# A change to a kernel

A Trainium2 kernel in raw Bass for eight cores. Each change is traced through the code before it is run; then its result is given, and at the end why.

## The inputs

From the reference program:

~~~python
kernel_name = 'mk_prb_d1_jaxref_1024_c22093'
def setup_inputs(seed: int = 0):
    np.random.seed(seed)
    _w = jnp.asarray
    def _L0_attn_setup():
        import jax, jax.numpy as jnp
        import numpy as np
        BSZ, T, DM, N = (8, 4096, 1024, 64)
        LN_EPS = 1e-05
        key = jax.random.key(seed)
        ks = jax.random.split(key, 7)
        return {'x': jax.random.normal(ks[0], (BSZ, T, DM), jnp.float32), 'log_A': jax.random.normal(ks[1], (DM, N), jnp.float32) * 0.01 - 4.0, 'B_param': jax.random.normal(ks[2], (DM, N), jnp.float32) * 0.01, 'C_param': jax.random.normal(ks[3], (DM, N), jnp.float32) * 0.01, 'D_param': jnp.ones((DM,), jnp.float32), 'log_dt': jax.random.normal(ks[4], (DM,), jnp.float32) * 0.01 - 4.0, 'ln_gamma': jnp.ones((DM,), jnp.float32), 'ln_beta': jnp.zeros((DM,), jnp.float32), 'W_out': jax.random.normal(ks[5], (DM, DM), jnp.float32) / np.sqrt(DM).astype(np.float32), 'b_out': jnp.zeros((DM,), jnp.float32)}
    _L0_attn_in = _L0_attn_setup()
    def _L0_ffn_setup():
        import jax, jax.numpy as jnp
        import numpy as np
        EMB = 1024
        FF = 4 * EMB
        def _ternary(w):
            scale = jnp.maximum(jnp.mean(jnp.abs(w)), 1e-08)
            w_t = jnp.clip(jnp.round(w / scale), -1.0, 1.0)
            return w + jax.lax.stop_gradient(w_t - w)
        key = jax.random.key(seed)
        kx, k1, k2, kb1, kb2 = jax.random.split(key, 5)
        x = jax.random.normal(kx, (4, 2048, EMB), dtype=jnp.float32)
        lim1 = 1.0 / np.sqrt(EMB)
        lim2 = 1.0 / np.sqrt(FF)
        W1 = jax.random.uniform(k1, (FF, EMB), jnp.float32, -lim1, lim1)
        b1 = jax.random.uniform(kb1, (FF,), jnp.float32, -lim1, lim1)
        W2 = jax.random.uniform(k2, (EMB, FF), jnp.float32, -lim2, lim2)
        b2 = jax.random.uniform(kb2, (EMB,), jnp.float32, -lim2, lim2)
        return {'x': x, 'W1': W1, 'b1': b1, 'W2': W2, 'b2': b2}
    _L0_ffn_in = _L0_ffn_setup()
    _d = {
        "L0_attn_x": _L0_attn_in["x"],
        "L0_attn_log_A": _L0_attn_in["log_A"],
        "L0_attn_B_param": _L0_attn_in["B_param"],
        "L0_attn_C_param": _L0_attn_in["C_param"],
        "L0_attn_D_param": _L0_attn_in["D_param"],
        "L0_attn_log_dt": _L0_attn_in["log_dt"],
        "L0_attn_ln_gamma": _L0_attn_in["ln_gamma"],
        "L0_attn_ln_beta": _L0_attn_in["ln_beta"],
        "L0_attn_W_out": _L0_attn_in["W_out"],
        "L0_attn_b_out": _L0_attn_in["b_out"],
        "L0_ffn_W1": _L0_ffn_in["W1"],
        "L0_ffn_b1": _L0_ffn_in["b1"],
        "L0_ffn_W2": _L0_ffn_in["W2"],
        "L0_ffn_b2": _L0_ffn_in["b2"],
    }
    _x0 = _d["L0_attn_x"]
    _d["L0_attn_x"] = jax.random.normal(jax.random.fold_in(jax.random.key(seed), 1), (8, 2048, 1024), dtype=_x0.dtype)
    del _x0
    return _d
~~~

## The kernel

This version passes the check below. Parts that the changes do not touch are left out, as marked.

~~~python
import math
import numpy as np
from contextlib import ExitStack
import concourse.bass as bass
import concourse.mybir as mybir
from concourse.bass_utils import run_bass_kernel_spmd
F32 = mybir.dt.float32
BF16 = mybir.dt.bfloat16
FP8 = mybir.dt.float8e4
U8 = mybir.dt.uint8
U32 = mybir.dt.uint32
AF = mybir.ActivationFunctionType
ALU = mybir.AluOpType
AX = mybir.AxisListType
T, D, NS, L, M, FF = 2048, 1024, 64, 128, 16, 4096
NU = 4
KX = 5
NKX = KX + 1
PAIRS = [(k, j) for k in range(NKX) for j in range(k + 1)]
NR = len(PAIRS)
NV = NR + NKX + 1
RW = 64
LAM0 = math.exp(-8.0)
TSn = 2048.0
EPS = 1e-5
NB, BT, NF, NP = 4, 512, 32, 16
ONE8, MINUS8 = 56.0, 184.0
NRES = 7
W1_ORDER = [7, 8, 9, 0, 10, 11, 1, 12, 13, 2, 14, 3, 4, 15, 5, 6]
W1_RANK = {p: i for i, p in enumerate(W1_ORDER)}
STREAM_SLOT = {7: 2, 8: 1, 9: 0, 10: 2, 11: 1, 12: 0, 13: 1, 14: 0, 15: 0}
STREAM_PREV = {10: 7, 11: 8, 12: 9, 13: 11, 14: 12, 15: 14}
STREAM_USE = {p: sum(1 for q in STREAM_SLOT if q < p and STREAM_SLOT[q] == STREAM_SLOT[p])
              for p in STREAM_SLOT}
NMR = 2 * NKX
CW = (NKX + 1) * NMR
RWID = 3 * 512 + 3 * 128
K_ORDER = [0, 1, NU] + list(range(2, NU))
BC_ORDER = [NU] + list(range(NU))
CUTS = [slice(0, 512), slice(512, 1024)]
RES_ORDER = [0, 1, 2, 3] + [e for q in range(2, M // 2) for e in (2 * q + 1, 2 * q)]
PRODUCTS = ["m1", "m5", "m2", "m6", "m3", "m4", "m7"]
NQ = M // 2
N_TOT2 = 74
W2_ORDER = list(range(3, NP)) + [0, 1, 2]
def _host_constants():
# ... lines 47 to 71 left out
    cC = np.zeros((128, CW))
    for hf in range(2):
        for k in range(NKX):
            cC[64 * hf:64 * hf + 64, k * NMR + 2 * k + hf] = 1.0
    cC[0:NMR, NKX * NMR:] = np.eye(NMR)
    cS = np.zeros((2 * NU, 2 * NU * 128))
    for r in range(2 * NU):
        cS[r, r * 128:(r + 1) * 128] = 1.0
    c["cS"] = cS.astype(np.float32)
    c["cC"] = cC.astype(np.float32)
    c["cID"] = np.eye(128, dtype=np.float32)
    return c
def build_nc():
    nc = bass.Bass("TRN2", target_bir_lowering=False)
    def din(name, shape):
        return nc.dram_tensor(name, shape, F32, kind="ExternalInput")
# ... lines 88 to 95 left out
    b2 = din("b2", [D])
    cP_in = din("cP", [128, (NU + 1) * 128])
    cQ_in = din("cQ", [128, M * NR])
    cWE_in = din("cWE", [NV, M * 128])
    cC_in = din("cC", [128, CW])
    cS_in = din("cS", [2 * NU, 2 * NU * 128])
    cID_in = din("cID", [128, 128])
    out_t = nc.dram_tensor("out", [T, D], F32, kind="ExternalOutput")
    scr_yw = nc.dram_tensor("scr_yw", [T, D], F32)
    cur = [16512]
    def place(size):
        at = cur[0]
        cur[0] = at + (size + 31) // 32 * 32
        assert cur[0] <= 229344, cur[0]
        return at
    def at(name, cols, dt, offset):
        return nc.alloc_sbuf_tensor_at(name, [128, cols], dt, offset=offset)
    a_W1Q = place(32768)
    a_W2Q = place(32768)
    a_H0 = place(32768)
    a_H1 = place(32768)
# ... lines 117 to 123 left out
    w1qw = w1q8[:, :].bitcast(U32)
    w2q8 = at("w2q8", NF * 1024, FP8, a_W2Q)
    w2qu = w2q8[:, :].bitcast(U8)
    w2qw = w2q8[:, :].bitcast(U32)
# ... lines 128 to 130 left out
    res1 = [at(f"res1_{i}", 2048, F32, a_W1Q + 8192 * (i + 1)) for i in range(3)]
    kr = [at(f"kr{i}", 2048, F32, a_W2Q + 8192 * i) for i in range(4)]
    rw = [at("rwA", 2048, F32, a_W1Q), at("rwB", 2048, F32, a_XT + 24576),
          at("rwC", 2048, F32, a_XT + 16384)]
    g2 = [at(f"g2_{i}", 2048, F32, (a_H2 if i < 4 else a_H1) + 8192 * (i % 4))
          for i in range(8)]
    p2 = [at("p2_0", 2048, F32, a_XT), at("p2_1", 2048, F32, a_R),
          at("p2_2", 2048, F32, a_XT + 8192)]
    u = [[at(f"u{i}_{k}", D, BF16, a_H0 + 10240 * i + 2048 * k) for k in range(NU + 1)]
         for i in range(2)]
    xn = [at(f"xn{i}", D, BF16, a_H0 + 20480 + 2048 * i) for i in range(4)]
    yT = [at(f"yT{i}", D, BF16, a_H0 + 28672 + 2048 * i) for i in range(2)]
    woT = at("woT", 8 * 1024, BF16, a_H1)
    gm = [at(f"gm{k}", D, BF16, a_H1 + 16384 + 2048 * k) for k in range(NU + 1)]
    VTs = [at(f"VTs{i}", 512, BF16, a_H1 + 26624 + 1024 * i) for i in range(2)]
    Va = [at(f"Va{i}", 8 * RW, BF16, a_H1 + 28672 + 1024 * i) for i in range(2)]
    S = at("S", 8 * NR, F32, a_H1 + 30720)
    mst = at("mst", 8 * NR, F32, a_H1 + 31392)
    cQs = [at(f"cQsb{i}", NR, BF16, a_H1 + 32064 + 64 * i) for i in range(2)]
    gx = [at(f"gx{i}", 1024, F32, a_H2 + 4096 * i) for i in range(4)]
    yws = [at(f"yws{i}", D, F32, a_H2 + 16384 + 4096 * i) for i in range(2)]
    PF = at("PF", (NU + 1) * 128, F32, a_H2 + 28672)
    wv = [at("wv0", M * 128, BF16, a_H2 + 24576), at("wv1", M * 128, BF16, a_R)]
    PP = [at(f"PP{i}", (NU + 1) * 128, BF16, a_R + 4096 + 1280 * i) for i in range(2)]
    cQ = at("cQs", M * NR, F32, a_R + 6656)
    lA = at("lA_s", 512, F32, a_W2Q)
    lBC = at("lBC_s", 1024, F32, a_W2Q + 2048)
    lB, lC = lBC[:, 0:512], lBC[:, 512:1024]
    dte = at("dte", 512, F32, a_W2Q + 6144)
    lG = at("lG", 512, F32, a_W2Q + 8192)
    mrow = at("mrow", 512, F32, a_W2Q + 10240)
    rD = at("rD", 512, BF16, a_XT + 4096)
    selb = at("selb", 256, BF16, a_XT + 5120)
    wk = [at(f"wk{k}", 512, F32, a_W2Q + 12288 + 2048 * k) for k in range(NKX)]
    sel8 = at("sel8", 2 * NU * 128, BF16, a_W2Q + 24576)
    mrg = at("mrg", 512, BF16, a_W2Q + 26624)
    gh = at("gh", 512, F32, a_XT + 2048)
    rows = at("rows", RWID, F32, a_XT + 6144)
    cC = at("cCs", CW, F32, a_XT + 14336)
    slot_at = [a_R, a_R + 4096, a_H0, a_H0 + 4096]
    xr = [at(f"xr{i}", D, F32, slot_at[i]) for i in range(4)]
    bo_bc = at("bo_bc", D, F32, a_MB)
    b2_bc = at("b2_bc", D, F32, a_R)
    bs = [at("bs0", 16 * 512, FP8, a_XT + 16384), at("bs1", 16 * 512, FP8, a_XT),
          at("bs2", 16 * 512, FP8, a_XT + 8192)]
    fold = [at(f"fold{i}", 512, F32, a_XT + 28672 + 2048 * i) for i in range(2)]
    as_ = [at("as0", 16 * 128, BF16, a_R), at("as1", 16 * 128, BF16, a_R + 4096),
           at("as2", 16 * 128, BF16, a_XT + 24576)]
    w2h = w2q8.ap().rearrange("p (i j n d) -> p j n i d", i=16, j=2, n=2, d=512)
    h0t = h[0].ap().rearrange("p (k i j t) -> p k j i t", k=4, i=16, j=2, t=128)
    def h_block(e, f):
        b, tk = e // 4, e % 4
        if b == 0:
            return h[0][:, tk * 4096 + f * 128:tk * 4096 + (f + 1) * 128]
        return h[b][:, f * BT + tk * 128:f * BT + (tk + 1) * 128]
    def h_half(e, j):
        b, tk = e // 4, e % 4
        if b == 0:
            return h0t[:, tk, j, :, :]
        return h[b].ap().rearrange("p (i j k t) -> p k j i t", i=16, j=2, k=4, t=128)[:, tk, j, :, :]
    def halves_of(t_, width):
        return t_.ap().rearrange("p (i d) -> p i d", d=width)
    def a_sum_at(q):
        if q == 0:
            return [halves_of(t_, 128) for t_ in as_]
        return [halves_of(as_[2], 128), h_half(1, 0), h_half(1, 1)]
    def slot_of(e):
        return e % 4
    def slot_use(e):
        return e // 4 + 1
# ... lines 201 to 204 left out
    def small(name, cols, dt=F32):
        return at(name, cols, dt, place(cols * (2 if dt == BF16 else 4)))
    cst = small("cst", 4)
    bns = small("bns", M * 12)
# ... lines 209 to 228 left out
    pX = nc.alloc_psum_tensor("pX", [128, 1024], F32)
    pQ = nc.alloc_psum_tensor("pQ", [128, 1024], F32)
    pY = nc.alloc_psum_tensor("pY", [128, 1024], F32)
    pW = nc.alloc_psum_tensor("pW", [128, 1024], F32)
    ptile = [pQ, pY, pW, pX]
    pA = [t_[:, hf * 512:(hf + 1) * 512] for t_ in ptile for hf in range(2)]
    pO = [pX if i == M - 1 else pW for i in range(M)]
    xbank = [pX[:, 0:512].bitcast(BF16), pX[:, 512:1024].bitcast(BF16)]
    vbank = pQ[:, 512:1024].bitcast(BF16)
    st = ExitStack()
    def sem(name):
        return st.enter_context(nc.semaphore(name))
    def quad_banks(q):
        t0, t1 = (pW, pX) if q % 2 == 1 else (pQ, pY)
        return {"a": t0[:, 0:512], "b": t0[:, 512:1024],
                "c": t1[:, 0:512], "d": t1[:, 512:1024]}
    def products_done(q, name):
        return 7 * q + PRODUCTS.index(name) + 1
    def bc_row(t, off, n=128, width=D):
        return bass.AP(t, off, [[0, n], [1, width]])
    with st:
# ... lines 250 to 252 left out
        d_abc = sem("d_abc")
# ... lines 254 to 276 left out
        d_sel = sem("d_sel")
        s_mrg = sem("s_mrg")
        s_bc = sem("s_bc")
        s_gm = sem("s_gm")
        s_mrow = sem("s_mrow")
        s_mev = sem("s_mev")
# ... lines 283 to 320 left out
        with nc.Block() as blk:
            @blk.sync
            def _(sy):
                sy.dma_start(rows[0:2, :], rows_in.ap()).then_inc(d_rows, 16)
                sy.dma_start(lA[:, :], abc_in.ap()[:, 0:512]).then_inc(d_lA, 16)
                sy.dma_start(lBC[:, :], abc_in.ap()[:, 512:1536]).then_inc(d_abc, 16)
                sy.wait_ge(d_lA, 16)
                for c in range(4):
                    sy.dma_start(gx[c][:, :],
                                 x_in.ap()[c * 128:(c + 1) * 128, :]).then_inc(d_x[c], 16)
                def load_x(c):
                    sy.wait_ge(s_xn, c - 3)
                    sy.dma_start(gx[c % 4][:, :],
                                 x_in.ap()[c * 128:(c + 1) * 128, :]).then_inc(d_xl[c % 4], 16)
                def load_w1_sum(p):
                    src = w1_in.ap()[p, :, :]
                    if p < 3:
                        sy.dma_start(res1[p][:, :], src).then_inc(d_res1[p], 16)
                    elif p < NRES:
                        if p == 3:
                            sy.wait_ge(s_mom, 1)
                            sy.wait_ge(s_bc, NU + 1)
                        sy.dma_start(kr[p - 3][:, :], src).then_inc(d_kr[p - 3], 16)
                    else:
                        sl = STREAM_SLOT[p]
                        if p in STREAM_PREV:
                            sy.wait_ge(s_ab1, W1_RANK[STREAM_PREV[p]] + 1)
                        sy.dma_start(rw[sl][:, :], src).then_inc(d_rw[sl], 16)
                load_x(4)
                load_x(5)
# ... lines 351 to 355 left out
                def load_w1_again(n):
# ... lines 357 to 365 left out
                    elif n < 8:
                        sy.wait_ge(s_wout, M)
                    else:
                        sy.wait_ge(s_q1, NRES + 1)
                    sy.dma_start(g2[n % 8][:, :],
                                 w1_in.ap()[NRES + n, :, :]).then_inc(d_g2[n % 8], 16)
                def load_w2_sum(i):
                    if i < 4:
                        sy.wait_ge(s_q1, 3 + i + 1)
                    else:
                        sy.wait_ge(s_ab2, i - 3)
                    sy.dma_start(kr[i % 4][:, :],
                                 w2_in.ap()[W2_ORDER[i], :, :]).then_inc(d_kr[i % 4], 16)
                def load_w2(n):
                    if n == 0:
                        sy.wait_ge(s_mm1, NF)
                    elif n == 1:
                        sy.wait_ge(s_ssm, M)
                    elif n == 2:
                        sy.wait_ge(s_mm1, 2 * NF)
                    else:
                        sy.wait_ge(s_q2, n + 1)
                    sy.dma_start(p2[n % 3][:, :], w2_in.ap()[3 + n, :, :]).then_inc(d_p2[n % 3], 16)
# ... lines 389 to 399 left out
                def load_xr(e):
                    i = slot_of(e)
                    sy.dma_start(xr[i][:, :],
                                 x_in.ap()[e * 128:(e + 1) * 128, :]).then_inc(d_xy[i], 16)
                def store(e):
                    i = slot_of(e)
                    sy.dma_start(out_t.ap()[e * 128:(e + 1) * 128, :],
                                 xr[i][:, :]).then_inc(d_out[i], 16)
                def wait_store(e):
                    sy.wait_ge(d_out[slot_of(e)], 16 * slot_use(e))
# ... lines 410 to 420 left out
                    sy.wait_ge(s_ep, 4 * q + 4)
                    store(2 * q)
                    if q + 2 < NQ:
                        wait_store(2 * q + 1)
                        load_xr(2 * q + 5)
                        wait_store(2 * q)
                        load_xr(2 * q + 4)
                sl = slice((M - 2) * 128, (M - 1) * 128)
                i = slot_of(M - 2)
                sy.wait_ge(s_ep, 4 * NQ - 3)
                sy.dma_start(out_t.ap()[sl, 512:1024], xr[i][:, 512:1024]).then_inc(d_out[i], 16)
                sy.wait_ge(s_ep, 4 * NQ - 1)
                store(M - 1)
                sy.wait_ge(s_ep, 4 * NQ)
                sy.dma_start(out_t.ap()[sl, 0:512], xr[i][:, 0:512]).then_inc(d_out[i], 16)
                for e in range(M - 4, M):
                    sy.wait_ge(d_out[slot_of(e)],
                               16 * (slot_use(e) + (1 if e == M - 2 else 0)))
            @blk.gpsimd
            def _(gp):
                gp.memset(wv[0][:, :], 0.0)
                gp.memset(wv[1][:, :], 0.0)
                gp.memset(Va[0][:, :], 0.0)
                gp.memset(Va[1][:, :], 0.0).then_inc(s_zero, 1)
                gp.dma_start(cID[:, :], cID_in.ap()).then_inc(d_cid, 16)
                gp.dma_start(sel8[0:2 * NU, :], cS_in.ap()).then_inc(d_sel, 16)
                gp.dma_start(cQ[:, :], cQ_in.ap()).then_inc(d_tab, 16)
                gp.dma_start(PF[:, :], cP_in.ap()).then_inc(d_tab, 16)
                gp.wait_ge(s_zero, 1)
                gp.dma_start(wv[0][0:NV, :], cWE_in.ap()).then_inc(d_we, 16)
                gp.dma_start(wv[1][RW:RW + NV, :], cWE_in.ap()).then_inc(d_we, 16)
                gp.wait_ge(d_x[1], 16)
                for q in range(4):
                    gp.dma_start(woT[:, q * 2048:(q + 1) * 2048],
                                 wo_in.ap()[q, :, :]).then_inc(d_wo[q // 2], 16)
                def store_yw(i):
                    gp.wait_ge(s_yWev, i + 1)
                    gp.dma_start(scr_yw.ap()[i * 128:(i + 1) * 128, :],
                                 yws[i % 2][:, :]).then_inc(d_yw[i % 2], 16)
                for i in range(M):
                    store_yw(i)
                for i in range(2):
                    gp.wait_ge(d_yw[i], 16 * 8)
                def add_projection(e):
                    i = slot_of(e)
                    gp.wait_ge(s_xs, RES_ORDER.index(e) + 1)
                    gp.dma_start(xr[i][:, :], scr_yw.ap()[e * 128:(e + 1) * 128, :],
                                 accum_op=ALU.add).then_inc(d_acc[i], 16)
                for q in range(NQ):
                    add_projection(RES_ORDER[2 * q])
                    add_projection(RES_ORDER[2 * q + 1])
            @blk.scalar
            def _(ac):
                ac.dma_start(gh[0:2 * NU, :], bass.AP(rows_in, 512, [[0, NU], [RWID, 2], [1, 512]])
                             ).then_inc(d_gh, 16)
                ac.dma_start(cC[:, :], cC_in.ap()).then_inc(d_cC, 16)
                ac.dma_start(par[:, :], par_in.ap()).then_inc(d_par, 16)
                ac.wait_ge(s_cst, 1)
                ac.activation(dump[:, 0:1], cst[:, 0:1], AF.Exp)
                ac.wait_ge(d_lA, 16)
                ac.activation(lA[:, :], lA[:, :], AF.Exp).then_inc(s_exp, 1)
                ac.wait_ge(s_row, 1)
                ac.activation(dte[:, :], pY[:, 0:512], AF.Exp).then_inc(s_exp, 1)
                ac.activation(dump[:, 1:2], cst[:, 0:1], AF.Sqrt, bias=cst[:, 2:3])
                mv3 = mv.ap().rearrange("p (c two) -> p c two", two=2)
                def gm_evict(i):
                    k = BC_ORDER[i]
                    ac.wait_ge(s_bc, i + 1)
                    ps = pW if i % 2 == 0 else pY
                    ac.activation(gm[k][:, :], ps[:, :], AF.Copy, bias=0.0,
                                  scale=1.0).then_inc(s_gm, 1)
                def sqrt1(g):
                    ac.wait_ge(s_var, g + 1)
                    ac.activation(sd.ap().unsqueeze(2)[:, 2 * g:2 * g + 2, :],
                                  mv3[:, 2 * g:2 * g + 2, 1:2], AF.Sqrt,
                                  bias=cst[:, 2:3]).then_inc(s_sq1, 1)
                def sqrt2(g):
                    ac.wait_ge(s_rs, g + 1)
                    ac.activation(sd2[:, 2 * g:2 * g + 2], y2[:, 2 * g:2 * g + 2], AF.Sqrt,
                                  bias=cst[:, 2:3]).then_inc(s_sq2, 1)
                def normalise(c):
                    ac.wait_ge(s_rs, c // 2 + 1)
                    if c >= 4:
                        ac.wait_ge(s_Q, c - 3)
                    ac.activation(xn[c % 4][:, :], gx[c % 4][:, :], AF.Identity,
                                  bias=sb[:, c:c + 1],
                                  scale=rstd[:, c:c + 1]).then_inc(s_xn, 1)
                def xT_evict(c):
                    ac.wait_ge(s_T, c + 1)
                    if c == 8:
                        ac.wait_ge(s_ab1, W1_RANK[10] + 1)
                    if c == 12:
                        ac.wait_ge(s_ab1, W1_RANK[13] + 1)
                    ac.activation(xT[:, c * 1024:(c + 1) * 1024], xbank[c % 2],
                                  AF.Copy, bias=0.0, scale=1.0).then_inc(s_xTev, 1)
                def VT_evict(c):
                    ac.wait_ge(s_vtr, c + 1)
                    if c >= 2:
                        ac.wait_ge(s_ssm, c - 1)
                    ac.activation(VTs[c % 2][:, :], vbank[:, 0:512], AF.Copy,
                                  bias=0.0, scale=1.0).then_inc(s_vt, 1)
                def abs1(n):
                    p = W1_ORDER[n]
                    if p >= NRES:
                        sl = STREAM_SLOT[p]
                        ac.wait_ge(d_rw[sl], 16 * (STREAM_USE[p] + 1))
                        src = dst = rw[sl]
                    else:
                        if p < 3:
                            ac.wait_ge(d_res1[p], 16)
                            src = res1[p]
                        else:
                            ac.wait_ge(d_kr[p - 3], 16)
                            src = kr[p - 3]
                        ac.wait_ge(s_ab1, n)
                        dst = junk
                    ac.activation(dst[:, :], src[:, :], AF.Abs,
                                  accum_out=ab1[:, n:n + 1]).then_inc(s_ab1, 1)
                def yT_evict(i):
                    ac.wait_ge(s_ssm, i + 1)
                    if i >= 2:
                        ac.wait_ge(s_wout, i - 1)
                    ac.activation(yT[i % 2][:, :], pY[:, :], AF.Copy,
                                  bias=0.0, scale=1.0).then_inc(s_yTev, 1)
                def yW_evict(i):
                    ac.wait_ge(s_wout, i + 1)
                    if i >= 2:
                        ac.wait_ge(d_yw[i % 2], 16 * (i // 2))
                    ac.activation(yws[i % 2][:, :], pO[i][:, :], AF.Copy,
                                  bias=0.0, scale=1.0).then_inc(s_yWev, 1)
                gm_evict(0)
                ac.wait_ge(s_mrg, 1)
                ac.activation(mrow[0:NMR, :], pQ[0:NMR, 512:1024], AF.Copy, bias=0.0,
                              scale=1.0).then_inc(s_mev, 1)
                gm_evict(1)
                sqrt1(0)
                gm_evict(2)
                normalise(0)
                gm_evict(3)
                gm_evict(4)
                sqrt2(0)
                normalise(1)
                xT_evict(0)
                VT_evict(0)
                xT_evict(1)
                yT_evict(0)
                VT_evict(1)
                sqrt1(1)
                normalise(2)
                sqrt2(1)
                normalise(3)
                yT_evict(1)
                xT_evict(2)
                VT_evict(2)
                xT_evict(3)
                abs1(0)
                yW_evict(0)
                sqrt1(2)
                normalise(4)
                sqrt2(2)
                for c in range(2, M):
                    yT_evict(c)
# ... lines 583 to 598 left out
                def gelu(b, f):
                    n = b * NF + f
                    ac.wait_ge(s_mm1, n + 1)
                    if b == 0:
                        dst = h0t[:, :, f % 2, f // 2, :]
                        src = pA[n % 8].rearrange("p (k t) -> p k t", k=4)
                    else:
                        dst = h[b][:, f * BT:(f + 1) * BT]
                        src = pA[n % 8]
                    ac.activation(dst, src, AF.Gelu,
                                  bias=b1s[:, f:f + 1]).then_inc(s_gelu, 1)
                def abs2(i):
                    ac.wait_ge(d_kr[i % 4], 16 * (i // 4 + 2))
                    if i < 13:
                        dst = kr[i % 4]
                    else:
                        ac.wait_ge(s_ab2, i)
                        dst = junk
                    ac.activation(dst[:, :], kr[i % 4][:, :], AF.Abs,
                                  accum_out=ab2[:, i:i + 1]).then_inc(s_ab2, 1)
                done = 0
# ... lines 620 to 625 left out
                def copy_partial(q, i, name, bank):
                    ac.wait_ge(s_mm2, products_done(q, name))
                    ac.activation(fold[i][:, :], quad_banks(q)[bank], AF.Copy, bias=0.0,
                                  scale=1.0).then_inc(s_copy, 1)
                def scale_residual(e):
                    i = slot_of(e)
                    ac.wait_ge(d_xy[i], 16 * slot_use(e))
                    ac.activation(xr[i][:, :], xr[i][:, :], AF.Identity, bias=sb[:, e:e + 1],
                                  scale=sa[:, e:e + 1]).then_inc(s_xs, 1)
                for q in range(NQ):
                    if q == 1:
# ... lines 637 to 649 left out
            def _(dv):
# ... lines 651 to 656 left out
                mv3 = mv.ap().rearrange("p (c two) -> p c two", two=2)
                def stats(c):
                    if c < 4:
                        dv.wait_ge(d_x[c], 16)
                    else:
                        dv.wait_ge(d_xl[c % 4], 16 * (c // 4))
                    dv.bn_stats(bns[:, c * 12:c * 12 + 6], gx[c % 4][:, 0:512])
                    dv.bn_stats(bns[:, c * 12 + 6:c * 12 + 12], gx[c % 4][:, 512:1024])
                def aggregate(g):
                    dv.bn_aggr(mv[:, 4 * g:4 * g + 2], bns[:, 24 * g:24 * g + 12])
                    dv.bn_aggr(mv[:, 4 * g + 2:4 * g + 4],
                               bns[:, 24 * g + 12:24 * g + 24]).then_inc(s_var, 1)
                def stats_pair(g):
                    stats(2 * g)
                    stats(2 * g + 1)
                    dv.drain()
                    aggregate(g)
                def finish_pair(g):
                    cs = slice(2 * g, 2 * g + 2)
                    dv.wait_ge(s_sq1, g + 1)
                    dv.reciprocal(rstd[:, cs], sd[:, cs])
                    dv.drain()
                    dv.tensor_tensor(vt1.ap().unsqueeze(2)[:, cs, :], mv3[:, cs, 1:2],
                                     rstd.ap().unsqueeze(2)[:, cs, :], ALU.mult)
                    dv.scalar_tensor_tensor(sb.ap().unsqueeze(2)[:, cs, :], mv3[:, cs, 0:1], -1.0,
                                            rstd.ap().unsqueeze(2)[:, cs, :],
                                            ALU.mult, ALU.mult)
                    dv.drain()
                    dv.tensor_tensor(y2[:, cs], vt1[:, cs], rstd[:, cs],
                                     ALU.mult).then_inc(s_rs, 1)
                    dv.tensor_scalar(sa[:, cs], rstd[:, cs], 1.0, None, ALU.add)
                def finish_pair2(g):
                    cs = slice(2 * g, 2 * g + 2)
                    dv.wait_ge(s_sq2, g + 1)
                    dv.reciprocal(rstd2[:, cs], sd2[:, cs])
                    dv.drain()
                def power(k):
                    dv.tensor_tensor(wk[k][:, :], wk[k - 1][:, :], lG[:, :],
                                     ALU.mult).then_inc(s_w, 1)
                dv.wait_ge(d_rows, 16)
                dv.tensor_tensor(rD[0:2, :], rows[0:2, 512:1024], rows[0:2, 1024:1536], ALU.mult)
                dv.tensor_copy(selb[0:2, :], rows[0:2, 1664:1920]).then_inc(s_rD, 1)
                dv.wait_ge(s_exp, 2)
                dv.tensor_tensor(lA[:, :], lA[:, :], dte[:, :], ALU.mult)
                dv.wait_ge(d_abc, 16)
                dv.tensor_tensor(lB, lB, dte[:, :], ALU.mult)
                dv.drain()
                dv.tensor_tensor(wk[0][:, :], lC, lB, ALU.mult).then_inc(s_w, 1)
                dv.tensor_scalar(lG[:, :], lA[:, :], LAM0, -TSn, ALU.subtract, ALU.mult)
                dv.drain()
                power(1)
                dv.drain()
                power(2)
                dv.drain()
                power(3)
                stats(0)
                dv.drain()
                power(4)
                stats(1)
                dv.drain()
                power(5)
                aggregate(0)
                dv.wait_ge(s_mrow, 1)
                dv.wait_ge(d_gh, 16)
                dv.tensor_tensor(mrg[0:2 * NU, :], pQ[0:2 * NU, 512:1024], gh[0:2 * NU, :],
                                 ALU.mult).then_inc(s_mrg, 1)
                finish_pair(0)
                v3 = [Va[i].ap().rearrange("p (b r) -> p b r", r=RW) for i in range(2)]
                m3 = mst.ap().rearrange("p (b r) -> p b r", r=NR)
                S3 = S.ap().rearrange("p (b r) -> p b r", r=NR)
                q3 = pQ[:, 0:8 * NR].rearrange("p (b r) -> p b r", r=NR)
                def make_u(c):
                    dv.wait_ge(s_xn, c + 1)
                    if c >= 2:
                        dv.wait_ge(s_ssm, c - 1)
                    for k in K_ORDER:
                        if c == 0:
                            dv.wait_ge(s_gm, BC_ORDER.index(k) + 1)
                        dv.tensor_tensor(u[c % 2][k][:, :], xn[c % 4][:, :], gm[k][:, :], ALU.mult)
                    if c == 0:
                        finish_pair2(0)
                        dv.wait_ge(d_tab, 32)
                    dv.tensor_scalar(cQs[c % 2][:, :], cQ[:, c * NR:(c + 1) * NR],
                                     rstd2[:, c:c + 1], None, ALU.mult)
                    dv.tensor_scalar(PP[c % 2][:, :], PF[:, :], rstd2[:, c:c + 1], None,
                                     ALU.mult).then_inc(s_u, 1)
                def make_V(c):
                    dv.wait_ge(s_Q, c)
                    if c == 1:
                        dv.tensor_copy(S3[:, :, :], q3).then_inc(s_S, 1)
                    else:
                        dv.tensor_tensor(S3[:, :, :], S3[:, :, :], q3, ALU.add).then_inc(s_S, 1)
                    dv.drain()
                    if c >= 2:
                        dv.wait_ge(s_vtr, c - 1)
                    dv.tensor_tensor(v3[c % 2][:, :, 0:NR], S3[:, :, :], m3[:, :, :],
                                     ALU.mult).then_inc(s_vm, 1)
                mom = pQ[:, 0:8 * NKX].rearrange("p (k b) -> p k b", b=8)
                dv.wait_ge(s_mom, 1)
                dv.wait_ge(d_par, 16)
                dv.wait_ge(s_zero, 1)
                for i in range(2):
                    dv.tensor_tensor(
                        v3[i][:, :, NR:NR + NKX],
                        mom.rearrange("p k b -> p b k"),
                        bet8.unsqueeze(2).to_broadcast([128, 8, NKX]), ALU.mult)
                    dv.tensor_tensor(v3[i][:, :, NR + NKX:NR + NKX + 1],
                                     D8.unsqueeze(2), bet8.unsqueeze(2), ALU.mult)
                for k in range(NKX):
                    r0 = k * (k + 1) // 2
                    inst = dv.tensor_tensor(
                        m3[:, :, r0:r0 + k + 1],
                        mom[:, k, :].unsqueeze(2).to_broadcast([128, 8, k + 1]),
                        gam8.unsqueeze(2).to_broadcast([128, 8, k + 1]), ALU.mult)
                inst.then_inc(s_vm, 1)
                make_u(0)
                make_u(1)
                make_V(1)
                stats(2)
                stats(3)
                dv.drain()
                aggregate(1)
                finish_pair(1)
                finish_pair2(1)
# ... lines 781 to 784 left out
                for c in range(2, M):
# ... lines 786 to 794 left out
                    if c % 2 == 1 and c // 2 + 2 < 8:
                        finish_pair2(c // 2 + 2)
                def set_threshold(src, o):
                    dv.tensor_scalar(thr[:, o:o + 1], src, 1.0 / (FF * D), 1e-8,
                                     ALU.mult, ALU.max)
                    dv.drain()
                    dv.tensor_scalar(thr[:, o + 1:o + 2], thr[:, o:o + 1], 0.5, None, ALU.mult)
                    dv.tensor_scalar(thr[:, o + 2:o + 3], thr[:, o:o + 1], -0.5, None, ALU.mult)
                    dv.drain()
                def quant(src, dst8, dstw, p, o, done):
                    cs = slice(p * 2048, (p + 1) * 2048)
                    ws = slice(p * 512, (p + 1) * 512)
                    dv.tensor_scalar(mb[p % 2][:, :], src[:, :], thr[:, o + 2:o + 3], MINUS8,
                                     ALU.is_lt, ALU.mult)
                    dv.tensor_scalar(dst8[:, cs], src[:, :], thr[:, o + 1:o + 2], ONE8,
                                     ALU.is_gt, ALU.mult)
                    dv.drain()
                    dv.tensor_tensor(dstw[:, ws], dstw[:, ws], mbw[p % 2],
                                     ALU.bitwise_or).then_inc(done, 1)
# ... lines 814 to 833 left out
                for p in range(NP):
# ... lines 835 to 840 left out
                    quant(src, w2qu, w2qw, p, 4, s_q2)
                def b_sum(dst, in0, in1, op, part, parts):
                    c = 16 // parts
                    cs = slice(part * c, (part + 1) * c)
                    return dv.tensor_tensor(dst[:, cs, :], in0[:, cs, :], in1[:, cs, :], op, saturate=False)
                bs3 = [halves_of(bs[i], 512) for i in range(3)]
                def prep(e):
                    i = slot_of(e)
                    dv.wait_ge(d_acc[i], 16 * slot_use(e))
                    dv.tensor_tensor(xr[i][:, :], xr[i][:, :], bo_bc[:, :], ALU.add)
                def a_sum_1(q):
                    dv.tensor_tensor(a_sum_at(q)[0], h_half(2 * q, 0), h_half(2 * q + 1, 1),
                                     ALU.add).then_inc(s_as, 1)
                def a_sum_2(q):
                    dv.tensor_tensor(a_sum_at(q)[1], h_half(2 * q, 0), h_half(2 * q, 1),
                                     ALU.add).then_inc(s_as, 1)
                def a_sum_3(q):
                    dv.tensor_tensor(a_sum_at(q)[2], h_half(2 * q + 1, 0), h_half(2 * q + 1, 1),
                                     ALU.add).then_inc(s_as, 1)
                def a_differences(q):
                    dv.tensor_tensor(h_half(2 * q + 1, 0), h_half(2 * q + 1, 0),
                                     h_half(2 * q, 0), ALU.subtract).then_inc(s_as, 1)
                    dv.tensor_tensor(h_half(2 * q, 1), h_half(2 * q, 1),
                                     h_half(2 * q + 1, 1), ALU.subtract).then_inc(s_as, 1)
# ... lines 865 to 926 left out
            def _(te):
                def bc_pair(ps, k):
                    for hf in range(2):
                        r = 2 * k + hf
                        inst = te.matmul(ps[:, hf * 512:(hf + 1) * 512],
                                         sel8[0:2 * NU, r * 128:(r + 1) * 128], mrg[0:2 * NU, :],
                                         start=True, stop=True)
                    inst.then_inc(s_bc, 1)
                def transpose_x(c):
                    te.wait_ge(s_xn, c + 1)
                    if c >= 2:
                        te.wait_ge(s_xTev, c - 1)
                    for b in range(8):
                        inst = te.transpose(xbank[c % 2][:, b * 128:(b + 1) * 128],
                                            xn[c % 4][:, b * 128:(b + 1) * 128], cID[:, :])
                    inst.then_inc(s_T, 1)
                def chunk_Q(c):
                    te.wait_ge(s_u, c + 1)
                    if c >= 1:
                        te.wait_ge(s_S, c)
                    for b in range(8):
                        inst = te.matmul(pQ[:, b * NR:(b + 1) * NR],
                                         xn[c % 4][:, b * 128:(b + 1) * 128], cQs[c % 2][:, :],
                                         start=True, stop=True)
                    inst.then_inc(s_Q, 1)
                def transpose_V(c):
                    te.wait_ge(s_vm, c + 1)
                    if c >= 1:
                        te.wait_ge(s_vt, c)
                    for i in range(4):
                        inst = te.transpose(vbank[:, i * 128:(i + 1) * 128],
                                            Va[c % 2][:, i * 128:(i + 1) * 128], cID[:, :])
                    inst.then_inc(s_vtr, 1)
                def ssm_local(c):
                    te.wait_ge(s_u, c + 1)
                    if c >= 1:
                        te.wait_ge(s_yTev, c)
                    for hb in range(2):
                        for k in K_ORDER:
                            for b in range(4 * hb, 4 * hb + 4):
                                bs = slice(b * 128, (b + 1) * 128)
                                te.matmul(pY[:, bs], u[c % 2][k][:, bs],
                                          PP[c % 2][:, k * 128:(k + 1) * 128],
                                          start=(k == 0 and b == 4 * hb), stop=False)
                def ssm_state(c):
                    te.wait_ge(s_vt, c + 1)
                    for b in range(8):
                        inst = te.matmul(pY[:, b * 128:(b + 1) * 128],
                                         VTs[c % 2][:, (b // 2) * 128:(b // 2 + 1) * 128],
                                         wv[b % 2][:, c * 128:(c + 1) * 128],
                                         start=False, stop=(b % 4 == 3))
                    inst.then_inc(s_ssm, 1)
                def wout(i):
                    te.wait_ge(s_yTev, i + 1)
                    if i == M - 1:
                        te.wait_ge(s_xTev, M)
                    elif i >= 1:
                        te.wait_ge(s_yWev, i)
                    for hf in range(2):
                        if i == 0:
                            te.wait_ge(d_wo[hf], 32)
                        for b in range(8):
                            q = hf * 4096 + b * 512
                            inst = te.matmul(pO[i][:, hf * 512:(hf + 1) * 512],
                                             yT[i % 2][:, b * 128:(b + 1) * 128],
                                             woT[:, q:q + 512],
                                             start=(b == 0), stop=(b == 7))
                    inst.then_inc(s_wout, 1)
                te.wait_ge(d_rows, 16)
                te.matmul(pY[:, 0:512], rows[0:2, 1536:1664], rows[0:2, 0:512],
                          start=True, stop=True).then_inc(s_row, 1)
                te.wait_ge(s_rD, 1)
                for hf in range(2):
                    inst = te.matmul(pW[:, hf * 512:(hf + 1) * 512],
                                     selb[0:2, hf * 128:(hf + 1) * 128], rD[0:2, :],
                                     start=True, stop=True)
                inst.then_inc(s_bc, 1)
                def moment(k):
                    te.wait_ge(s_w, k + 1)
                    inst = te.matmul(pQ[0:NMR, 512:1024], cC[:, k * NMR:(k + 1) * NMR],
                                     wk[k][:, :], start=(k == 0), stop=(k == NKX - 1))
                    if k == NKX - 1:
                        inst.then_inc(s_mrow, 1)
                def moment_columns():
                    te.wait_ge(s_mev, 1)
                    mom = pQ[:, 0:8 * NKX].rearrange("p (k h j) -> p j k h", h=2, j=4)
                    for j in range(4):
                        inst = te.matmul(mom[:, j, :, :], mrow[0:NMR, j * 128:(j + 1) * 128],
                                         cC[0:NMR, NKX * NMR:CW], start=True, stop=True)
                    inst.then_inc(s_mom, 1)
                te.wait_ge(d_cC, 16)
                for k in range(NKX):
                    moment(k)
                te.wait_ge(s_exp, 2)
                te.wait_ge(d_sel, 16)
                te.wait_ge(s_mrg, 1)
                bc_pair(pY, 0)
                te.wait_ge(s_gm, 1)
                bc_pair(pW, 1)
                moment_columns()
                te.wait_ge(s_gm, 2)
                bc_pair(pY, 2)
                te.wait_ge(s_gm, 3)
                bc_pair(pW, 3)
                te.wait_ge(d_cid, 16)
                transpose_x(0)
                transpose_V(0)
                transpose_x(1)
                chunk_Q(0)
                te.wait_ge(s_gm, NU + 1)
                te.wait_ge(d_we, 32)
                ssm_local(0)
                ssm_state(0)
                transpose_V(1)
                chunk_Q(1)
                ssm_local(1)
                ssm_state(1)
                transpose_x(2)
                transpose_V(2)
                transpose_x(3)
                wout(0)
                for c in range(2, M):
                    if c + 1 < M:
                        chunk_Q(c)
# ... lines 1051 to 1058 left out
                te.wait_ge(s_tot1, 1)
                te.matmul(pQ[:, 0:1], onesf[:, :], tot[:, 0:1],
                          start=True, stop=True).then_inc(s_sc, 1)
                wout(M - 1)
                def mm1(b, f):
# ... lines 1064 to 1076 left out
                    if n == N_TOT2:
                        te.wait_ge(s_gelu, n - 3)
                        te.wait_ge(s_tot2, 1)
                        te.matmul(pA[(n + 4) % 8][:, 0:1], onesf[:, :], tot[:, 1:2],
                                  start=True, stop=True).then_inc(s_sc, 1)
                    if n == N_TOT2 + 4:
                        te.wait_ge(s_thr2, 1)
                    x3 = xT[:, b * 4096:(b + 1) * 4096].rearrange("p (c k t) -> p k c t", c=4, k=8)
                    for k in range(8):
                        inst = te.matmul(pA[n % 8],
                                         w1q8[:, f * 1024 + k * 128:f * 1024 + (k + 1) * 128],
                                         x3[:, k, :, :], start=(k == 0), stop=(k == 7))
                    inst.then_inc(s_mm1, 1)
                def product(ps, a, b, onto=False):
                    for i in range(16):
                        inst = te.matmul(ps, a[:, i, :], b[:, i, :],
                                         start=(i == 0 and not onto), stop=(i == 15),
                                         skip_group_check=onto)
                    inst.then_inc(s_mm2, 1)
                def quad(q):
                    bank = quad_banks(q)
# ... lines 1098 to 1102 left out
                    elif q == 1:
                        te.wait_ge(s_gelu, NB * NF)
                    else:
                        te.wait_ge(s_ep, 4 * (q - 1))
                    if q == 0:
# ... lines 1108 to 1137 left out
    def halves(a):
        return a.reshape(2, 512, NS).transpose(0, 2, 1).reshape(128, 512)
    def cols(a):
        return a.reshape(8, 128).T
# ... lines 1142 to 1176 left out
~~~

## The check

Each version is built for the chip and then run in the instruction-level simulator with its race detector on. The run must end, and the outputs must be finite and agree with the reference within bounds. A version can fail by a data race, a semaphore race, a deadlock, NaN or inf, wrong values, a read of memory that it has not written, or a refusal by the build. The simulator fills memory that was never written with NaN and refuses most reads of bytes that still belong to an earlier tile.

## Change 1, to the kernel above

~~~diff
--- before.py
+++ after.py
@@ -158,7 +158,7 @@
     lB, lC = lBC[:, 0:512], lBC[:, 512:1024]
     dte = at("dte", 512, F32, a_W2Q + 6144)
     lG = at("lG", 512, F32, a_W2Q + 8192)
-    mrow = at("mrow", 512, F32, a_W2Q + 10240)
+    mrow = [at("mrow0", 512, F32, a_W2Q + 10240), at("mrow1", 512, F32, a_W2Q + 27648)]
     rD = at("rD", 512, BF16, a_XT + 4096)
     selb = at("selb", 256, BF16, a_XT + 5120)
     wk = [at(f"wk{k}", 512, F32, a_W2Q + 12288 + 2048 * k) for k in range(NKX)]
@@ -442,8 +442,9 @@
                 gp.memset(wv[1][:, :], 0.0)
                 gp.memset(Va[0][:, :], 0.0)
                 gp.memset(Va[1][:, :], 0.0).then_inc(s_zero, 1)
+                gp.dma_start(sel8[0:2 * NU, :], cS_in.ap()).then_inc(d_sel, 16)
+                gp.wait_ge(d_abc, 16)
                 gp.dma_start(cID[:, :], cID_in.ap()).then_inc(d_cid, 16)
-                gp.dma_start(sel8[0:2 * NU, :], cS_in.ap()).then_inc(d_sel, 16)
                 gp.dma_start(cQ[:, :], cQ_in.ap()).then_inc(d_tab, 16)
                 gp.dma_start(PF[:, :], cP_in.ap()).then_inc(d_tab, 16)
                 gp.wait_ge(s_zero, 1)
@@ -489,6 +490,11 @@
                     ps = pW if i % 2 == 0 else pY
                     ac.activation(gm[k][:, :], ps[:, :], AF.Copy, bias=0.0,
                                   scale=1.0).then_inc(s_gm, 1)
+                def moment_row(i):
+                    ac.wait_ge(s_mrow, i + 1)
+                    src = pQ[0:NMR, 512:1024] if i == 0 else pX[0:NMR, 0:512]
+                    ac.activation(mrow[i][0:NMR, :], src, AF.Copy, bias=0.0,
+                                  scale=1.0).then_inc(s_mev, 1)
                 def sqrt1(g):
                     ac.wait_ge(s_var, g + 1)
                     ac.activation(sd.ap().unsqueeze(2)[:, 2 * g:2 * g + 2, :],
@@ -549,12 +555,11 @@
                     ac.activation(yws[i % 2][:, :], pO[i][:, :], AF.Copy,
                                   bias=0.0, scale=1.0).then_inc(s_yWev, 1)
                 gm_evict(0)
-                ac.wait_ge(s_mrg, 1)
-                ac.activation(mrow[0:NMR, :], pQ[0:NMR, 512:1024], AF.Copy, bias=0.0,
-                              scale=1.0).then_inc(s_mev, 1)
+                moment_row(0)
                 gm_evict(1)
                 sqrt1(0)
                 gm_evict(2)
+                moment_row(1)
                 normalise(0)
                 gm_evict(3)
                 gm_evict(4)
@@ -709,17 +714,18 @@
                 power(2)
                 dv.drain()
                 power(3)
-                stats(0)
                 dv.drain()
                 power(4)
-                stats(1)
                 dv.drain()
                 power(5)
-                aggregate(0)
+                stats(0)
                 dv.wait_ge(s_mrow, 1)
                 dv.wait_ge(d_gh, 16)
                 dv.tensor_tensor(mrg[0:2 * NU, :], pQ[0:2 * NU, 512:1024], gh[0:2 * NU, :],
                                  ALU.mult).then_inc(s_mrg, 1)
+                stats(1)
+                dv.drain()
+                aggregate(0)
                 finish_pair(0)
                 v3 = [Va[i].ap().rearrange("p (b r) -> p b r", r=RW) for i in range(2)]
                 m3 = mst.ap().rearrange("p (b r) -> p b r", r=NR)
@@ -1003,19 +1009,23 @@
                 inst.then_inc(s_bc, 1)
                 def moment(k):
                     te.wait_ge(s_w, k + 1)
-                    inst = te.matmul(pQ[0:NMR, 512:1024], cC[:, k * NMR:(k + 1) * NMR],
-                                     wk[k][:, :], start=(k == 0), stop=(k == NKX - 1))
-                    if k == NKX - 1:
+                    dst = pQ[0:NMR, 512:1024] if k < NU else pX[0:NMR, 0:512]
+                    inst = te.matmul(dst, cC[:, k * NMR:(k + 1) * NMR], wk[k][:, :],
+                                     start=(k in (0, NU)), stop=(k in (NU - 1, NKX - 1)))
+                    if k in (NU - 1, NKX - 1):
                         inst.then_inc(s_mrow, 1)
                 def moment_columns():
-                    te.wait_ge(s_mev, 1)
+                    te.wait_ge(s_mev, 2)
                     mom = pQ[:, 0:8 * NKX].rearrange("p (k h j) -> p j k h", h=2, j=4)
                     for j in range(4):
-                        inst = te.matmul(mom[:, j, :, :], mrow[0:NMR, j * 128:(j + 1) * 128],
-                                         cC[0:NMR, NKX * NMR:CW], start=True, stop=True)
+                        for i in range(2):
+                            inst = te.matmul(mom[:, j, :, :],
+                                             mrow[i][0:NMR, j * 128:(j + 1) * 128],
+                                             cC[0:NMR, NKX * NMR:CW], start=(i == 0),
+                                             stop=(i == 1))
                     inst.then_inc(s_mom, 1)
                 te.wait_ge(d_cC, 16)
-                for k in range(NKX):
+                for k in range(NKX - 1):
                     moment(k)
                 te.wait_ge(s_exp, 2)
                 te.wait_ge(d_sel, 16)
@@ -1023,6 +1033,7 @@
                 bc_pair(pY, 0)
                 te.wait_ge(s_gm, 1)
                 bc_pair(pW, 1)
+                moment(NKX - 1)
                 moment_columns()
                 te.wait_ge(s_gm, 2)
                 bc_pair(pY, 2)
~~~

### Trace

**Step 1. The hunks.**
- `mrow` becomes two buffers. `mrow0` keeps its address, and `mrow1` is new at `a_W2Q + 27648`, 2048 bytes per partition.
- GpSimd issues the `sel8` DMA before `cID`, with a new `gp.wait_ge(d_abc, 16)` between them.
- ScalarE gains `moment_row(i)`, which waits on `s_mrow`, reads `pQ[0:12, 512:1024]` or `pX[0:12, 0:512]`, writes `mrow[i]` and increments `s_mev`.
- ScalarE's order: `moment_row(0)` replaces the block that waited on `s_mrg`, and `moment_row(1)` follows `gm_evict(2)`.
- VectorE moves `stats(0)`, `stats(1)` and `aggregate(0)` around the `mrg` product.
- TensorE splits the moments. k = 0..3 go to pQ bank 1, and k = 4, 5 go to pX bank 0. `s_mrow` now reaches 2.
- `moment_columns` waits for `s_mev` 2 and sums two matmuls per j.
- `moment(5)` moves after `bc_pair(pW, 1)`.

**Step 2. The space of `mrow1`.** Does it overlap a live buffer? `sel8` runs from 24576 for 1024 bf16 columns, ending at 26624. `mrg` takes 1024 bytes and ends at 27648. `mrow1` ends at 29696, inside the 32768 region. `kr[3]` (24576 to 32768) covers all three. Its load comes after `sy.wait_ge(s_mom, 1)` and `sy.wait_ge(s_bc, NU + 1)`, issued at p = 3. `s_mom` follows the matmuls that read both `mrow` buffers, and `s_bc` 5 follows the last `bc_pair`. No overlap in time.

**Step 3. The GpSimd queue.** Can the new wait stall for ever? `d_abc` is raised by the sync engine's third DMA, which nothing precedes with a wait. `cID`, `cQ` and `PF` are only delayed, and their readers wait on `d_cid` 16 and `d_tab` 32. `sel8` is still awaited through `d_sel`. That closes it.

**Step 4. The split of the sums.** Is the arithmetic unchanged? `cC` for k has ones only in column 2k + hf, so k = 0..3 fill rows 0 to 7 of pQ and leave 8 to 11 zero. `mrg` reads rows 0 to 7 (`2 * NU` = 8), exactly what is complete at `s_mrow` 1. k = 4 starts pX with `start=True`; k = 5 adds and stops. Rows 8 to 11 are then in pX with zeros elsewhere, so the identity matmuls of `mrow0` and `mrow1` add up to the old row set.

In `moment_columns`, j = 0 runs i = 0 with start, then i = 1 adding; j = 1 starts again. The Trainium skill's PSUM page says a starting matmul clears the written bits of the whole bank over its quadrants, not the data. Each j finishes its pair before the next start, and the columns are disjoint, so no partial sum is lost. j = 3 behaves likewise.

**Step 5. pX bank 0.** Who else touches it? `transpose_x(0)` writes `xbank[0]`, after `moment_columns` on the same TensorE queue. That call has waited for `s_mev` 2, hence for ScalarE's read of pX. Between `moment(4)` and `moment(5)` TensorE writes only pY and pW, so the open group in pX keeps its bits. ScalarE reads rows 0 to 11, all of which the matmuls write.

**Step 6. Waiting cycles.**
- TensorE: moments 0..4 need `s_w` 5; `bc_pair(pY, 0)` needs `s_mrg` 1; `bc_pair(pW, 1)` needs `s_gm` 1; `moment(5)` needs `s_w` 6; `moment_columns` needs `s_mev` 2.
- ScalarE: `gm_evict(0)` needs `s_bc` 1; `moment_row(0)` needs `s_mrow` 1; `gm_evict(1)` needs `s_bc` 2; `sqrt1(0)` needs `s_var` 1; `gm_evict(2)` needs `s_bc` 3; `moment_row(1)` needs `s_mrow` 2.
- VectorE reaches `s_w` 6 without those engines' later work. It then waits for `d_x[0]`, `s_mrow` 1 and `d_gh`, raises `s_mrg`, and after `stats(1)` raises `s_var`.

Every need precedes its use and no cycle forms. `s_mrow` is raised only by TensorE and `s_mev` only by ScalarE, both in order, so no wait has two possible sources.

**Step 7. VectorE's moved statistics.** Each `stats` writes `bns` columns; `dv.drain()` now stands before `aggregate(0)` and after `stats(1)`, covering both halves. `power(4)` and `power(5)` keep a drain in front of each. The move of `stats(0)` behind `power(5)` needs no further order, since it shares no bytes with `wk`.

**Step 8. The removed wait on `s_mrg`.** The block removed was `ac.wait_ge(s_mrg, 1)` before the activation reading `pQ[0:NMR, 512:1024]`. `s_mrg` is raised by VectorE's `dv.tensor_tensor(mrg[0:2 * NU, :], pQ[0:2 * NU, 512:1024], ...)`. So the wait did two things: it implied the moments were finished, and it put ScalarE's read of pQ bank 1 after VectorE's read of the same bank. What orders those two reads now?

ScalarE waits only for `s_mrow` 1 after `gm_evict(0)`, whose `s_bc` 1 came from the early `rD` matmuls. VectorE waits for `s_mrow` 1 and `d_gh`. Neither waits on the other before reading: VectorE's wait on `s_sq1` comes afterwards in `finish_pair(0)`, and ScalarE first depends on VectorE's `s_mrg` through TensorE and `gm_evict(1)`, after its own read. The same TensorE increment releases both engines.

Both accesses cover partitions 0 to 7 of pQ columns 512 to 1023, one 2 KiB bank in quadrant 0. The PSUM page states that two different engines on one bank and quadrant at the same time raise a collision, ScalarE read with VectorE read included, with wrong data for the readers. Each read streams 512 columns, so they overlap whenever `stats(0)` and the `gh` load are done by then. If VectorE is late, waiting for x or finishing `stats(0)`, the reads may miss each other in time, but no semaphore makes that so.

**Step 9. Later uses of pQ bank 1.** `transpose_V(0)` overwrites it after TensorE has waited for `s_mrg` 1 and `s_mev` 2, so both readers are finished. The lack of order is confined to the two reads.

**Step 10. Weighing.** Values, space, semaphores and queue order hold. The one fault is the unordered pair of reads by ScalarE and VectorE on pQ bank 1, quadrant 0, from which the old `s_mrg` wait kept them apart. It is met early, before any output exists. What remains uncertain is whether the detector counts two reads and whether they overlap in the simulated schedule. The forecast is a PSUM bank conflict, reported as a data race.

Verdict before the run: it fails with a data race (chance of passing: 30 in 100).

### Result

The version failed with a data race.

~~~text
PsumBankConflict: PSUM bank conflict (core 0): DVE READ(pQ) and the earlier Activation READ(pQ) both use PSUM bank 3, partitions 0-31, and nothing orders them: the earlier instruction is Activation instruction #9 and engine DVE is only synchronized with Activation instructions through #6.
Prior Instruction I-478 : ACT Activation out=[dt.float32@mrow0_117_set:[[512, 12], [1, 512]]] in=[dt.float32@pQ_set+512:[[1024, 12], [1, 512]], 0, 1, 0] func=ActivationFunctionType.Copy  update:S[s_mev]++1
Current Instruction I-1171 : DVE TensorTensor out=[dt.bfloat16@mrg_128_set:[[512, 8], [1, 512]]] in=[dt.float32@pQ_set+512:[[1024, 8], [1, 512]], dt.float32@gh_129_set:[[512, 8], [1, 512]]] op=AluOpType.mult  update:S[s_mrg]++1
~~~

## Trying a fix

Step 8 found it: Activation #9 is `moment_row(0)`'s read of 12 partitions, and DVE's `mrg` product reads 8. Both use bank 3, partitions 0-31; DVE knows Activation only through #6. The dropped `ac.wait_ge(s_mrg, 1)` must return before `moment_row(0)`.

~~~diff
--- before.py
+++ after.py
@@ -556,4 +556,5 @@
                                   bias=0.0, scale=1.0).then_inc(s_yWev, 1)
                 gm_evict(0)
+                ac.wait_ge(s_mrg, 1)
                 moment_row(0)
                 gm_evict(1)
~~~

ScalarE now reads pQ bank 1 only after VectorE's increment of `s_mrg`. VectorE reaches it without waiting for ScalarE beyond `s_exp` 2, so no cycle forms. The pX read is ordered by `s_mrow` 2, and `transpose_x(0)` comes after `s_mev` 2. A second fault behind the early stop, in the paired matmuls or the new buffer, is possible but none shows in the printed lines. Chance of passing: 90 in 100.

The patched version passed the check.

The pass confirms that the order suffices for the pair; the patched version was not run on a chip. It cures the fault: ScalarE's copy now follows VectorE's product. What it gives up is the early start of `moment_row(0)`, which now also waits for `stats(0)` and the `gh` load. The split sums stay. The wait did not have to return there: `dv.wait_ge(s_mev, 1)` before the `mrg` product would order the two reads the other way round, and by the printed lines it closes no cycle; that version was not run. No run tested the moved statistics or GpSimd order alone.

## Why change 1 failed

The rule comes from the Trainium skill's PSUM page: two engines need an order on one bank and quadrant, reads against reads included. Before the change, `ac.wait_ge(s_mrg, 1)` put ScalarE's copy after VectorE's product. No cycle follows from its return, since `s_mrg` needs nothing from `moment_row(0)`. On a chip, reads that overlap raise `PSUM_COLLISION` and mostly return wrong data by that page.

The trace in hindsight. Step 8 decided it. One phrase there is too wide: "they overlap whenever `stats(0)` and the `gh` load are done by then"; ScalarE must also have finished `gm_evict(0)`. Step 2 rested on left-out lines for the order in which the sync engine calls `load_w1_sum`, since the wait stands only at p = 3 and `kr[3]` is loaded at p = 6. Step 10's doubt is settled in part: the detector does count two reads, but its report is of missing order and does not show whether they overlapped in time. The patched version passed, which agrees with Step 6's finding of no cycle and Step 10's of one fault.

To carry over. When a change replaces a wait on a later semaphore with one on an earlier semaphore, list every order the old wait implied. Check in particular whether it kept two engines' accesses, reads included, apart in one PSUM bank and quadrant.
